# A change to a kernel

A Trainium2 kernel in raw Bass. Each change is traced through the code before it is run; then its result is given, and at the end why.

## The inputs

The reference program's inputs, by name, type and shape:

~~~text
x: float32 [16, 56, 128]
ctx_1024: float32 [16, 1500, 128]
mask_BxS2_bk0: bool [16, 1500]
mask_BxS_bk0: bool [16, 56]
g_xattn: float32 [2]
g_ffn: float32 [2]
L0_xattn_Wq: float32 [128, 1024]
L0_xattn_Wkv: float32 [128, 2048]
L0_xattn_Wout: float32 [1024, 128]
L0_xattn_bout: float32 [128]
L0_ffn_input_ids: int32 [2, 64]
L0_ffn_gate_w: float32 [16, 128]
L0_ffn_gate_b: float32 [16]
L0_ffn_w13: float32 [16, 128, 128]
L0_ffn_w2: float32 [16, 128, 64]
L0_ffn_w13_s: float32 [128, 128]
L0_ffn_w2_s: float32 [128, 64]
L1_xattn_Wq: float32 [128, 128]
L1_xattn_Wk: float32 [128, 128]
L1_xattn_Wv: float32 [128, 128]
L1_xattn_gru_wih: float32 [384, 128]
L1_xattn_gru_whh: float32 [384, 128]
L1_xattn_gru_bih: float32 [384]
L1_xattn_gru_bhh: float32 [384]
L1_xattn_slot_norm_w: float32 [128]
L1_xattn_input_norm_w: float32 [128]
L1_ffn_gate_w: float32 [128, 32]
L1_ffn_gate_b: float32 [32]
L1_ffn_w1: float32 [32, 128, 512]
L1_ffn_b1: float32 [32, 512]
L1_ffn_w2: float32 [32, 512, 128]
L1_ffn_b2: float32 [32, 128]
~~~

## The kernel

This version passes the check below. Parts that the changes do not touch are left out, as marked.

~~~python
from contextlib import ExitStack
import concourse.bass as bass
from concourse import mybir
F32 = mybir.dt.float32
BF16 = mybir.dt.bfloat16
I32 = mybir.dt.int32
U32 = mybir.dt.uint32
U8 = mybir.dt.uint8
ALU = mybir.AluOpType
ACT = mybir.ActivationFunctionType
AX = mybir.AxisListType
B, S, D, M = 16, 56, 128, 1500
T = B * S
HALF = T // 2
NT = T // 128
H, DH = 16, 64
QT = 128 // H
TILES = S // QT
BT = B * TILES
KB, KN = 4, M // 4
KP, KC = 125, 3
ITEMS = BT * KB
BIG = 1e30
NOTHING = BT
UNUSED = BT + 1
KEY_BUFS = 4
AHEAD = 2
E0, F0, TOP0, ROUTE = 16, 64, 4, 2.5
PAIRS = E0 // 2
PARTS = 96
CP, CC = 125, 12
GB = 8
GROUPS = B // GB
QB = GB // 2
QS = QB * S
ITERS = 3
HB = 2 * QB
CH = CC // 2
PHASES = 2 * ITERS
KW = 129
WIDE = 96
E1, F1, TOP1, CAP = 32, 512, 2, 68
FC = F1 // 128
SLOTS = E1 * CAP
ST = SLOTS // 128
YC = (ST + 3) // 4
TRASH = SLOTS
EARLY = 8
def build_program(nc, t):
    with ExitStack() as ctx:
        def sb(name, shape, dt=F32):
            return ctx.enter_context(nc.sbuf_tensor(name, shape, dt))
        def sem(name):
            return ctx.enter_context(nc.semaphore(name))
        mean_w = sb("mean_w", [128, 128])
        ones = sb("ones", [128, 128])
        ones_b = sb("ones_b", [128, 128], BF16)
        ident = sb("ident", [128, 128])
        before = sb("before", [128, 128])
        before_b = sb("before_b", [128, 128], BF16)
        iota_e = sb("iota_e", [128, E1])
        eps_ln = sb("eps_ln", [128, 1])
        eps_rms = sb("eps_rms", [128, 1])
        mean_rows = sb("mean_rows", [B, 128])
        gates_in = sb("gates_in", [128, 4])
        gates = sb("gates", [128, 4])
        bout = sb("bout", [128, 1])
        xT = sb("xT", [128, T])
        xln = sb("xln", [128, T])
        ln_tiles = sb("ln_tiles", [128, 3 * T])
        cen, sq, rstd = (ln_tiles[:, k * T:(k + 1) * T] for k in range(3))
        ln_s = sb("ln_s", [128, NT])
        folded = sb("folded", [128, 2 * H * 128])
        G = folded[:, 0:H * 128].rearrange("p (h j) -> p h j", h=H)
        MO = folded[:, H * 128:].rearrange("p (h j) -> p h j", h=H)
        MS = sb("MS", [128, 128])
# ... lines 77 to 155 left out
        def carve(n, where="region"):
            tile = {"region": region, "work": work, "early": early, "early_rest": early_rest}[where]
            used[where] += n
            assert used[where] <= tile.shape[1]
            return tile[:, used[where] - n:used[where]]
# ... lines 161 to 183 left out
        P = [carve(KN, "work") for _ in range(2)]
        PT = carve(KC * 128, "work").rearrange("p (c r) -> p c r", c=KC)
# ... lines 186 to 201 left out
        A = [carve(CC * S, "work").rearrange("p (c s) -> p c s", c=CC) for _ in range(2)]
        UnN = carve(QB * 128, "work").rearrange("p (s d) -> p s d", s=QB)
        slots_x = carve(2 * QS, "work").rearrange("p (a s) -> p a s", a=2)
        qT_all = carve(2 * (QS + WIDE - S), "work")
# ... lines 206 to 220 left out
        ps = ctx.enter_context(nc.psum_tensor("ps", [128, 8, 512], F32))
# ... lines 222 to 322 left out
        a_att = sem("a_att")
        u_mm = sem("u_mm")
        z_add = sem("z_add")
        z_rec = sem("z_rec")
# ... lines 327 to 358 left out
        def half(h):
            return slice(h * HALF, (h + 1) * HALF)
        def bcast(ap, n):
            return ap.unsqueeze(len(ap.shape)).to_broadcast([*ap.shape, n])
        def over_tiles(ap):
            return ap.unsqueeze(1).to_broadcast([ap.shape[0], NT, ap.shape[1]])
        def phases(eng, phase):
            for g in range(GROUPS):
                phase(g, 0, g * PHASES)
                with eng.Fori(0, ITERS - 1) as it:
                    for w in (1, 2):
                        phase(g, w, eng.snap(it * 2 + (g * PHASES + w)))
                phase(g, PHASES - 1, g * PHASES + PHASES - 1)
        def quad(g, k):
            return slice((g * 2 + k) * QS, (g * 2 + k + 1) * QS)
        def slot_rows_after(c):
            return (min((c + 1) * 512, SLOTS) - 1) // (4 * CAP) * 4 + 3
        def expert_rows_after(c):
            return 4 * c - 6
        def loads_next(g, w):
            return w == 0 or (w == PHASES - 1 and g + 1 < GROUPS)
        def prepares(g, w):
            return w < PHASES - 1 or g + 1 < GROUPS
        @block.sync
        def _(sp):
            sp.dma_start(xT[:, :], t["xT"]).then_inc(ld_x, 16)
            ctx_b = t["ctx"].rearrange("b (p c) d -> b p (c d)", p=CP)
            def load_batch(dst, b, done):
                for p0, p1 in ((0, 112), (112, CP)):
                    sp.dma_start(dst[p0:p1, :], ctx_b[bass.ds(b, 1), p0:p1, :].rearrange("a p c -> (a p) c")).then_inc(done, 16)
# ... lines 389 to 396 left out
            sp.dma_start(qm8[:, :], t["q_mask"]).then_inc(ld_mask, 16)
            for k in range(2, KEY_BUFS):
                load_batch(mctx[k], k, ld_mctx[k])
            small = [(gates_in[:, 0:2], t["g_xattn"].to_broadcast([128, 2])),
                     (gates_in[:, 2:4], t["g_ffn"].to_broadcast([128, 2])),
                     (bout[:, :], t["bout"]), (gw0[:, :], t["gw0"]), (gb0[:, :], t["gb0"].to_broadcast([128, E0])),
                     (ws[:, :], t["ws"]), (w2s[:, :], t["w2s"]), (wq1[:, :], t["wq1"]), (wk1[:, :], t["wk1"]),
                     (wv1[:, :], t["wv1"]), (wih[:, :], t["wih"]), (whh[:, :], t["whh"]), (bih[:, :], t["bih"]),
                     (bhh[:, :], t["bhh"]), (wslot[:, :], t["wslot"]), (wkey[:, :], t["wkey"]), (gw1[:, :], t["gw1"]),
                     (gb1[:, :], t["gb1"].to_broadcast([128, E1])), (b1T[:, :, :], t["b1T"]), (b2T[:, :], t["b2T"])]
            assert len(small) == SMALL
            for dst, src in small:
                sp.dma_start(dst, src).then_inc(ld_small, 16)
            with sp.Fori(1, B // KEY_BUFS) as i:
                for k in range(KEY_BUFS):
                    sp.wait_ge(key_sq, i * KEY_BUFS + (k - KEY_BUFS + 1))
                    sp.wait_ge(key_add, i * KEY_BUFS + (k - KEY_BUFS + 1))
                    load_batch(mctx[k], i * KEY_BUFS + k, ld_mctx[k])
            sp.wait_ge(items_ok, 1)
            n = sp.value_load(item_n[0:1, 0:1], min_val=1, max_val=ITEMS)
            def load_item(j, k):
                blk = sp.value_load(item_blk[0:1, bass.ds(j, 1)], min_val=0, max_val=B * KB - 1)
                sp.wait_ge(s_mm, j + 1)
                sp.dma_start(ictxT[k], t["ctxT_blk"][bass.ds(blk, 1), :, :].rearrange("a p c -> (a p) c")).then_inc(ld_itemT[k], 16)
                sp.dma_start(mask_row[k][0:1, 0:KN], t["kv_blk"][bass.ds(blk, 1), :]).then_inc(ld_itemT[k], 16)
            with sp.Fori(0, (n + 1) // 2) as i:
                for k in range(2):
                    load_item(sp.snap(i * 2 + k), k)
            for k in range(AHEAD):
                load_item(sp.snap((n + 1) // 2 * 2 + k), k)
            sp.wait_ge(ld_item[0], (n + 1) // 2 * 16 + 16)
            sp.wait_ge(y_mm, 2)
            for g in range(GROUPS):
                for s in range(GB):
                    if g:
                        sp.wait_ge(u_mm, (g * PHASES - 2) * QB + s + 1)
                    for p0, p1 in ((0, 112), (112, CP)):
                        sp.dma_start(keys[p0:p1, s, :, 0:128],
                                     ctx_b[g * GB + s, p0:p1, :].rearrange("p (c d) -> p c d", c=CC)).then_inc(ld_keys[s], 16)
                    sp.dma_start(keysT[:, s, :], t["ctxT"][g * GB + s]).then_inc(ld_keys[s], 16)
            sp.wait_ge(u_mm, GROUPS * PHASES * QB)
            for e in range(0, E1 - EARLY, 4):
                sp.dma_start(late_w[:, e:e + 4, :], t["w12"][:, EARLY + e:EARLY + e + 4, :]).then_inc(ld_late[e // 4], 16)
            sp.wait_ge(st_xe, 16 * TOP1 * NT)
            for part, (j0, j1) in enumerate(((0, 8), (8, ST))):
                sp.dma_start(xe[:, j0:j1, :], xe_dram[j0 * 128:j1 * 128, :].rearrange("(n p) d -> p n d", p=128)).then_inc(ld_xe[part], 16)
            for c in range(YC):
                sp.wait_ge(yt_ev, c + 1)
                j0, j1 = 4 * c, min(4 * c + 4, ST)
                sp.dma_start(ys_dram[j0 * 128:j1 * 128, :].rearrange("(n p) d -> p n d", p=128), ysr[:, j0:j1, :]).then_inc(st_ys, 16)
            for j0, j1 in ((0, 4), (4, NT)):
                sp.wait_ge(out_s, 2 * j1)
                sp.dma_start(t["out"].rearrange("(n p) d -> p n d", p=128)[:, j0:j1, :], xtok[:, j0:j1, :]).then_inc(st_out, 16)
            sp.wait_ge(st_out, 32)
        @block.gpsimd
        def _(gp):
            gp.memset(mean_w[:, :], 1.0 / D).then_inc(const, 1)
            gp.memset(ones[:, :], 1.0).then_inc(const, 1)
            gp.memset(ones_b[:, :], 1.0).then_inc(const, 1)
            gp.memset(eps_ln[:, :], 1e-5).then_inc(const, 1)
            gp.memset(eps_rms[:, :], 1e-6).then_inc(const, 1)
            gp.memset(key_sel[:, :, :], 0.0).then_inc(const, 1)
            gp.memset(ident[:, :], 0.0).then_inc(const, 1)
            gp.wait_ge(const, 7)
            gp.affine_select(out=ident[:, :], in_=ident[:, :], compare_op=ALU.not_equal, fill=1.0, base=0,
                             pattern=[[-1, 128]], channel_multiplier=1).then_inc(const, 1)
            gp.affine_select(out=before[:, :], in_=ones[:, :], compare_op=ALU.is_gt, fill=0.0, base=0,
                             pattern=[[1, 128]], channel_multiplier=-1).then_inc(const, 1)
            gp.affine_select(out=bstep[:, :], in_=ones[:BT, 0:TILES - 1], compare_op=ALU.is_ge, fill=0.0,
                             base=-B, pattern=[[-B, TILES - 1]], channel_multiplier=1).then_inc(const, 1)
            gp.affine_select(out=key_sel[:, :, :], in_=key_sel[:, :, :], compare_op=ALU.not_equal, fill=1.0 / M,
                             base=0, pattern=[[1, B], [-1, B]], channel_multiplier=0).then_inc(const, 1)
            gp.iota(iota_e[:, :], pattern=[[1, E1]], base=0, channel_multiplier=0,
                    allow_small_or_imprecise_dtypes=True).then_inc(const, 1)
            gp.iota(iota_r, pattern=[[1, ITEMS]], base=0, channel_multiplier=0,
                    allow_small_or_imprecise_dtypes=True).then_inc(const, 1)
# ... lines 473 to 498 left out
                    gp.tensor_tensor(padd[k % 2][:CP, :], padd6[:CP, 0:CC // 4 * 128], padd6[:CP, CC // 4 * 128:], ALU.add).then_inc(key_add3, 1)
            gp.wait_ge(key_sq, B)
            gp.wait_ge(key_sum, B + 2)
            gp.wait_ge(plan_list, 1)
            gp.dma_start(w13, t["w13"]).then_inc(ld_ffn0, 16)
            gp.dma_start(w2p, t["w2p"]).then_inc(ld_ffn0, 16)
            gp.wait_ge(items_ok, 1)
            gp.wait_ge(qa_ev, 2 * H)
            n = gp.value_load(item_n[0:1, 0:1], min_val=1, max_val=ITEMS)
            def item_queries(j, k, loads):
                bt = gp.value_load(item_bt[0:1, bass.ds(j, 1)], min_val=0, max_val=BT)
                gp.wait_ge(ld_itemT[k], loads)
                gp.wait_ge(s_mm, j + 1)
                gp.tensor_copy(Qk[k].rearrange("p (h q) -> p h q", h=H), tilesT[:, :, bass.ds(bt * QT, QT)])
                gp.tensor_scalar(mask_b[k][0:1, 0:KN], mask_row[k][0:1, 0:KN], -1.0, BIG, ALU.add, ALU.mult).then_inc(q_tile, 1)
            for k in range(AHEAD):
                item_queries(k, k, 32)
            with gp.Fori(0, (n + 1) // 2) as i:
                for k in range(2):
                    item_queries(gp.snap(i * 2 + (k + AHEAD)), k, i * 32 + 64)
            gp.tensor_copy(ident_b, ident[:, :]).then_inc(pair_ok, 1)
            gp.memset(parts, 0.0).then_inc(pair_ok, 1)
            gp.memset(pair_sel, 0.0).then_inc(pair_ok, 1)
            gp.wait_ge(pair_ok, 3)
            for r in range(0, PARTS, 32):
                rows = pair_sel[r:r + E0].rearrange("p e (a i) -> p e a i", a=2)
                gp.affine_select(out=rows, in_=rows, compare_op=ALU.not_equal, fill=1.0, base=0,
                                 pattern=[[-2, PAIRS], [-1, 2], [0, F0]], channel_multiplier=1).then_inc(pair_ok, 1)
            gp.wait_ge(pair_ok, 6)
            gp.wait_ge(y_mm, 2)
            gp.memset(qT_all, 0.0).then_inc(q_pad, 1)
            gp.wait_ge(rk_sd, 1)
            def key_rms(g):
                for s in range(GB):
                    if g:
                        gp.wait_ge(u_mm, (g * PHASES - 2) * QB + s + 1)
                    gp.tensor_copy(keys[:, s, :, 128:KW], rms[:, g * GB + s, :].unsqueeze(2)).then_inc(key_col, 1)
            def slot_squares(u, k):
                gp.wait_ge(sl_ok, u + 1)
                gp.tensor_tensor(sq1, slots_x[:, k, :], slots_x[:, k, :], ALU.mult).then_inc(q_sq, 1)
            key_rms(0)
            gp.wait_ge(x_new, 4)
            gp.dma_start(early_w[:, :, :], t["w12"][:, 0:EARLY, :]).then_inc(ld_early, 16)
            slot_squares(0, 0)
            def phase(g, w, u):
                if prepares(g, w):
                    slot_squares(u + 1, 1 - w % 2)
                if w == PHASES - 1 and g + 1 < GROUPS:
                    key_rms(g + 1)
            phases(gp, phase)
            gp.wait_ge(ln_out, 8)
            gp.memset(xeT[:, SLOTS:], 0.0).then_inc(wide_ok, 1)
            for k in range(2):
                gp.memset(hT[k][:, FC * CAP:], 0.0).then_inc(wide_ok, 1)
            gp.wait_ge(slot_ok, 2)
            gp.wait_ge(tok_ev, 4)
            for k in range(TOP1):
                for j in range(NT):
                    gp.indirect_dma_start(xe_dram, bass.IndirectOffsetOnAxis(ap=sidx[:, k, j:j + 1].bitcast(U32), axis=0),
                                          xtok[:, j, :], None).then_inc(st_xe, 16)
            gp.wait_ge(st_ys, 16 * YC)
            for j in range(NT):
                for k in range(TOP1):
                    gp.indirect_dma_start(yg[:, k, j * 128:(j + 1) * 128], None, ys_dram,
                                          bass.IndirectOffsetOnAxis(ap=gidx[:, k, j:j + 1].bitcast(U32), axis=0)).then_inc(ld_yg[j // 2], 16)
        @block.scalar
        def _(act):
            def ln(k):
                for h in range(2):
                    act.wait_ge(ln_cent, 2 * k + h + 1)
                    act.activation(sq[:, half(h)], cen[:, half(h)], ACT.Square).then_inc(ln_sq, 1)
                act.wait_ge(ln_var, k + 1)
                act.activation(ln_s[:, :], ps[:, 2, 0:NT], ACT.Sqrt, bias=eps_ln[:, :]).then_inc(ln_sd, 1)
# ... lines 572 to 574 left out
            def squares(i, k, b):
                act.wait_ge(ld_mctx[k], i * 32 + 32)
                act.wait_ge(key_ss, b + 1)
                act.activation(msq[k % 2][:CP, :], mctx[k][:CP, :], ACT.Square).then_inc(key_sq, 1)
# ... lines 579 to 585 left out
            def head_queries(b):
                for h in range(2):
                    act.wait_ge(qa_mm, b * 2 + (h + 1))
                    act.copy(tilesT[:, bass.ds(b, 1), half(h)], ps[:, h, 0:HALF].unsqueeze(1)).then_inc(qa_ev, 1)
# ... lines 590 to 599 left out
            def probabilities(j, k):
                act.wait_ge(m_neg, j + 1)
                act.activation(rescale[:, bass.ds(j, 1)], m_before[:, k:k + 1], ACT.Exp, bias=m_minus[:, k:k + 1])
                act.activation(P[k], ps[:, k, 0:KN], ACT.Exp, bias=m_minus[:, k:k + 1],
                               accum_out=l_block[:, bass.ds(j, 1)]).then_inc(p_exp, 1)
            def keep_result(j):
                dst = act.value_load(item_dst[0:1, bass.ds(j, 1)], min_val=0, max_val=UNUSED)
                act.wait_ge(ot_mm, j + 1)
                act.copy(tilesT[:, :, bass.ds(dst * QT, QT)], ps[:, 4, 0:128].rearrange("p (h q) -> p h q", h=H)).then_inc(ot_ev, 1)
            def load_rows(j, k):
                blk = act.value_load(item_blk[0:1, bass.ds(j, 1)], min_val=0, max_val=B * KB - 1)
                act.dma_start(ictx[k][:KP, :, :], t["ctx_blk"][bass.ds(blk, 1), :, :].rearrange("a (p c) d -> (a p) c d", c=KC)).then_inc(ld_item[k], 16)
            act.wait_ge(items_ok, 1)
            n = act.value_load(item_n[0:1, 0:1], min_val=1, max_val=ITEMS)
            load_rows(0, 0)
            for k in range(AHEAD):
                probabilities(k, k)
            with act.Fori(0, (n + 1) // 2) as i:
                for k in range(2):
                    j = act.snap(i * 2 + k)
                    act.wait_ge(pt_mm, j + 1)
                    act.wait_ge(o_mm, j + 2)
                    act.copy(PT[:KP].rearrange("p c r -> p (c r)"), ps[:KP, 2, 0:KC * 128]).then_inc(pt_ev, 1)
                    load_rows(j + 1, 1 - k)
                    probabilities(j + AHEAD, k)
                    keep_result(j)
            keep_result(act.snap((n + 1) // 2 * 2))
            act.wait_ge(key_ss, B + 2)
            act.activation(rms[:, :, :], sumsq[:, :, :], ACT.Sqrt, bias=eps_rms[:CP, :], scale=1.0 / D).then_inc(rk_sd, 1)
            ln(1)
            act.wait_ge(lg0_mm, 1)
            act.activation(sc0[:, :, :].rearrange("p n e -> p (n e)"), ps[:, 4, 0:NT * E0], ACT.Sigmoid).then_inc(sc0_ok, 1)
            for j in range(2 * (PAIRS + 1)):
                p = 128 if j // 2 < PAIRS else F0
                act.wait_ge(e0_mm, j + 1)
                if j >= 2:
                    act.wait_ge(e0_up, j - 1)
                act.activation(sg[j % 2][:p, :], ps[:p, 2 * (j % 2), 0:HALF], ACT.Silu).then_inc(e0_act, 1)
            act.wait_ge(g1_mm, 2)
            act.copy(G1[:, :], ps[:, 6, 0:128]).then_inc(g1_ev, 1)
            act.copy(F1w[:, :], ps[:, 7, 0:3 * D]).then_inc(g1_ev, 1)
            ln(2)
            def exponentials(g, k, u, m):
                (s, h), a, b = divmod(m, 2), m // 2 % 2, g * GB + k * QB + m // 2
                act.wait_ge(a_neg, u * HB + (m + 1))
                if not isinstance(u, int) or u * QB + s >= 2:
                    act.wait_ge(u_mm, u * QB + (s - 1))
                for c in range(CH):
                    q = h * CH + c
                    i = act.activation(A[a][:CP, q, :], ps[:CP, 2 + 2 * a + h, c * S:(c + 1) * S], ACT.Exp,
                                       bias=nb[:, a, q:q + 1], scale=rkey[:, b, q:q + 1], accum_out=sm[:, a, q:q + 1])
                i.then_inc(a_exp, 1)
            def gates_of(v):
                act.wait_ge(gate_mm, v + 1)
                act.activation(rt, ps[:, 0, 0:QS], ACT.Tanh, bias=hb[:, 0:1], scale=0.5).then_inc(gru_t, 1)
                act.activation(zt, ps[:, 0, QS:2 * QS], ACT.Tanh, bias=hb[:, 1:2], scale=0.5).then_inc(gru_t, 1)
                act.wait_ge(gru_v, v * 2 + 2)
                act.activation(nt, tmp, ACT.Tanh, bias=bih[:, 2:3]).then_inc(gru_n, 1)
            def slot_rms(u):
                act.wait_ge(q_var, u + 1)
                act.activation(rstd1, ps[:, 0, 0:QS], ACT.Sqrt, bias=eps_rms[:, :]).then_inc(q_sd, 1)
            slot_rms(0)
            exponentials(0, 0, 0, 0)
            exponentials(0, 0, 0, 1)
            def phase(g, w, u):
                k = w % 2
                for m in range(HB):
                    if m + 2 < HB:
                        exponentials(g, k, u, m + 2)
                    elif prepares(g, w):
                        exponentials(g + w // (PHASES - 1), 1 - k, u + 1, m + 2 - HB)
                    if m == 0 and (g, w) != (0, 0):
                        gates_of(u - 1)
                    if m == 2 and prepares(g, w):
                        slot_rms(u + 1)
            phases(act, phase)
            gates_of(GROUPS * PHASES - 1)
            ln(3)
            act.wait_ge(rt1, 3)
            act.activation(pr, lg, ACT.Exp).then_inc(rt1_exp, 1)
            for c in range(4):
                act.wait_ge(tok_mm, c + 1)
                j0, j1 = ((0, 4), (4, NT))[c % 2]
                dst = (xtok, rtok)[c // 2][:, j0:j1, :].rearrange("p n d -> p (n d)")
                act.copy(dst, ps[:, 4 + c, 0:(j1 - j0) * 128]).then_inc(tok_ev, 1)
            def expert_rows(c):
                w = min(512, SLOTS - 512 * c)
                act.wait_ge(xe_mm, c + 1)
                act.copy(xeT[:, 512 * c:512 * c + w], ps[:, 4 + c % 2, 0:w]).then_inc(xe_ev, 1)
            expert_rows(0)
            expert_rows(1)
            def slot_rows(c):
                j0, j1 = 4 * c, min(4 * c + 4, ST)
                act.wait_ge(yt_mm, c + 1)
                act.copy(ysr[:, j0:j1, :].rearrange("p n d -> p (n d)"), ps[:, 6 + c % 2, 0:(j1 - j0) * 128]).then_inc(yt_ev, 1)
            for e in range(E1):
                act.wait_ge(h_b, e + 1)
                if e >= 2:
                    act.wait_ge(ye_mm, e - 1)
                act.activation(hT[e % 2][:, 0:FC * CAP], hx[e % 2].rearrange("p c n -> p (c n)"), ACT.Gelu).then_inc(h_ok, 1)
                for c in range(2, YC):
                    if expert_rows_after(c) + 1 == e:
                        expert_rows(c)
                for c in range(YC):
                    if slot_rows_after(c) + 2 == e:
                        slot_rows(c)
# ... lines 706 to 709 left out
        def _(v):
# ... lines 711 to 724 left out
            def chain(signal):
                count = [0]
                def step(ins, wait=True):
                    count[0] += 1
                    ins.then_inc(signal, 1)
                    if wait:
                        v.wait_ge(signal, count[0])
                step.count = count
                return step
# ... lines 734 to 743 left out
            def key_squares(b, k):
                v.wait_ge(key_sq, b + 1)
                v.tensor_reduce(sumsq[:, bass.ds(b, 1), :], msq[k][:CP, :].rearrange("p (a c d) -> p a c d", a=1, d=D),
                                AX.X, ALU.add).then_inc(key_ss, 1)
# ... lines 748 to 807 left out
            def block_maximum(j, k):
                v.wait_ge(s_mm, j + 3)
                v.scalar_tensor_tensor(m_before[:, k:k + 1], m_run[:, :], not_first[:, bass.ds(j, 1)],
                                       first_neg[:, bass.ds(j, 1)], ALU.mult, ALU.add).then_inc(m_prev, 1)
                v.tensor_reduce(m_block[:, k:k + 1], ps[:, k, 0:KN], AX.X, ALU.max).then_inc(s_max, 1)
                v.wait_ge(m_prev, j + 1)
                v.wait_ge(s_max, j + 1)
                v.tensor_tensor(m_run[:, :], m_block[:, k:k + 1], m_before[:, k:k + 1], ALU.max).then_inc(m_new, 1)
                v.wait_ge(m_new, j + 1)
                v.tensor_scalar(m_minus[:, k:k + 1], m_run[:, :], -1.0, None, ALU.mult).then_inc(m_neg, 1)
            def accumulate(j):
                v.wait_ge(p_exp, j + 1)
                v.scalar_tensor_tensor(l_run[:, :], l_run[:, :], rescale[:, bass.ds(j, 1)], l_block[:, bass.ds(j, 1)],
                                       ALU.mult, ALU.add).then_inc(l_ok, 1)
                v.wait_ge(l_ok, j + 1)
                v.reciprocal(l_inv[:, :], l_run[:, :]).then_inc(rl_ok, 1)
                v.wait_ge(o_mm, j + 3)
                v.scalar_tensor_tensor(acc, acc, rescale[:, bass.ds(j, 1)], ps[:, 3, 0:128],
                                       ALU.mult, ALU.add).then_inc(acc_ok, 1)
                v.wait_ge(acc_ok, j + 1)
                v.wait_ge(rl_ok, j + 1)
                v.tensor_scalar(On, acc, l_inv[:, :], None, ALU.mult).then_inc(on_ok, 1)
# ... lines 830 to 894 left out
                if j >= 2:
                    v.wait_ge(e0_y, j - 1)
                v.tensor_tensor(hh[j % 2][:p, :], sg[j % 2][:p, :], ps[:p, 2 * (j % 2) + 1, 0:HALF], ALU.mult).then_inc(e0_up, 1)
                v.wait_ge(e0_up, j + 1)
                if j // 2 < PAIRS:
                    v.wait_ge(e0_share, j + 1)
                    v.tensor_tensor(hh[j % 2], hh[j % 2], ps[:, 6 + j % 2, 0:HALF], ALU.mult).then_inc(e0_h, 1)
            v.wait_ge(e0_y, 2 * (PAIRS + 1))
            for h in range(2):
                v.scalar_tensor_tensor(xT[:, half(h)], ps[:, 4 + h, 0:HALF], gates[:, 2:3], xT[:, half(h)],
                                       ALU.mult, ALU.add).then_inc(x_new, 1)
            v.wait_ge(x_new, 4)
            ln(2)
            v.wait_ge(rk_ok, 1)
            v.wait_ge(ln_out, 6)
            v.wait_ge(hb_ok, 3)
            def maxima(g, k, u, m):
                (s, h), a, b, n = divmod(m, 2), m // 2 % 2, g * GB + k * QB + m // 2, u * HB + m
                c = slice(h * CH, (h + 1) * CH)
                v.wait_ge(a_mm, n + 1)
                v.tensor_reduce(mx[:, a, c], ps[:CP, 2 + 2 * a + h, 0:CH * S].rearrange("p (c s) -> p c s", s=S),
                                AX.X, ALU.max).then_inc(a_max, 1)
                v.wait_ge(a_max, n + 1)
                v.scalar_tensor_tensor(nb[:, a, c], mx[:, a, c], -1.0, rkey[:, b, c], ALU.mult, ALU.mult).then_inc(a_neg, 1)
            def attention(g, k, u, m):
                (s, h), a, b, n = divmod(m, 2), m // 2 % 2, g * GB + k * QB + m // 2, u * HB + m
                c = slice(h * CH, (h + 1) * CH)
                v.wait_ge(a_exp, n + 1)
                v.reciprocal(rs[:, a, c], sm[:, a, c]).then_inc(a_rec, 1)
                v.wait_ge(a_rec, n + 1)
                v.tensor_tensor(rs[:, a, c], rs[:, a, c], rkey[:, b, c], ALU.mult).then_inc(a_w, 1)
                v.wait_ge(a_w, n + 1)
                v.tensor_tensor(A[a][:CP, c, :], A[a][:CP, c, :], bcast(rs[:, a, c], S), ALU.mult).then_inc(a_att, 1)
            def update(u, s):
                n, a = u * QB + s, s % 2
                v.wait_ge(u_mm, n + 1)
                v.tensor_scalar(zr[:, a, :], ps[:S, 6 + a, 128:KW], 1e-6, None, ALU.add).then_inc(z_add, 1)
                v.wait_ge(z_add, n + 1)
                v.reciprocal(zr[:, a, :], zr[:, a, :]).then_inc(z_rec, 1)
                v.wait_ge(z_rec, n + 1)
                v.tensor_scalar(UnN[:S, s, :], ps[:S, 6 + a, 0:128], zr[:, a, :], None, ALU.mult).then_inc(un_ok, 1)
            def gru_inputs(v_):
                v.wait_ge(ut_mm, v_ + 1)
                v.tensor_scalar(Un, ps[:, 1, 0:QS], wkey[:, 0:1], None, ALU.mult).then_inc(u_ok, 1)
                v.tensor_scalar(hn, ps[:, 1, QS:2 * QS], bhh[:, 2:3], None, ALU.add).then_inc(hn_ok, 1)
            def gru_candidate(v_):
                v.wait_ge(hn_ok, v_ + 1)
                v.wait_ge(gru_t, v_ * 2 + 2)
                v.scalar_tensor_tensor(tmp, rt, 1.0, hn, ALU.add, ALU.mult).then_inc(gru_v, 1)
                v.wait_ge(gru_v, v_ * 2 + 1)
                v.scalar_tensor_tensor(tmp, tmp, 0.5, ps[:, 1, 0:QS], ALU.mult, ALU.add).then_inc(gru_v, 1)
            def gru_slots_new(v_, k, dst):
                v.wait_ge(gru_n, v_ + 1)
                v.tensor_tensor(rt, slots_x[:, k, :], nt, ALU.subtract).then_inc(gru_new, 1)
                v.wait_ge(gru_new, v_ * 2 + 1)
                v.scalar_tensor_tensor(rt, zt, 1.0, rt, ALU.add, ALU.mult).then_inc(gru_new, 1)
                v.wait_ge(gru_new, v_ * 2 + 2)
                return v.scalar_tensor_tensor(dst, rt, 0.5, nt, ALU.mult, ALU.add)
            def finish(v_, g, k):
                gru_slots_new(v_, k, tmp).then_inc(gru_last, 1)
                v.wait_ge(gru_last, g * 2 + k + 1)
                v.scalar_tensor_tensor(xT[:, quad(g, k)], tmp, gates[:, 1:2], xT[:, quad(g, k)], ALU.mult, ALU.add).then_inc(x_new, 1)
            def slot_norm(u, k):
                v.wait_ge(q_sd, u + 1)
                v.reciprocal(rstd1, rstd1).then_inc(q_rec, 1)
                v.wait_ge(q_rec, u + 1)
                v.scalar_tensor_tensor(sn, slots_x[:, k, :], wslot[:, 0:1], rstd1, ALU.mult, ALU.mult).then_inc(q_sn, 1)
            def queries(u, k):
                v.wait_ge(q_mm, u + 1)
                v.tensor_scalar(qT[:, k, 0:QS], ps[:, 1, 0:QS], wkey_s[:, :], None, ALU.mult).then_inc(q_ok, 1)
            v.tensor_copy(slots_x[:, 0, :], xln[:, quad(0, 0)]).then_inc(sl_ok, 1)
            v.wait_ge(sl_ok, 1)
            slot_norm(0, 0)
            v.wait_ge(q_pad, 1)
            queries(0, 0)
            maxima(0, 0, 0, 0)
            maxima(0, 0, 0, 1)
            attention(0, 0, 0, 0)
            def phase(g, w, u):
                k = w % 2
                gru = (g, w) != (0, 0)
                for m in range(HB):
                    if m == 0 and gru:
                        update(u - 1, QB - 1)
                        gru_inputs(u - 1)
                    if m + 2 < HB:
                        maxima(g, k, u, m + 2)
                    elif prepares(g, w):
                        maxima(g + w // (PHASES - 1), 1 - k, u + 1, m + 2 - HB)
                    if m == 5 and prepares(g, w):
                        queries(u + 1, 1 - k)
                    if m + 1 < HB:
                        attention(g, k, u, m + 1)
                    elif prepares(g, w):
                        attention(g + w // (PHASES - 1), 1 - k, u + 1, 0)
                    if m == 0 and gru:
                        gru_candidate(u - 1)
                    if m == 1:
                        if w in (0, PHASES - 1):
                            if gru:
                                finish(u - 1, g - (w == 0), 1 - k)
                            if loads_next(g, w):
                                v.tensor_copy(slots_x[:, 1 - k, :], xln[:, quad(g + (w > 0), 1 - k)]).then_inc(sl_ok, 1)
                        else:
                            gru_slots_new(u - 1, 1 - k, slots_x[:, 1 - k, :]).then_inc(sl_ok, 1)
                    if m in (2, 4, 6):
                        update(u, m // 2 - 1)
                    if m == 3 and prepares(g, w):
                        v.wait_ge(sl_ok, u + 2)
                        slot_norm(u + 1, 1 - k)
            phases(v, phase)
            last = GROUPS * PHASES - 1
            update(last, QB - 1)
            gru_inputs(last)
            gru_candidate(last)
            finish(last, GROUPS - 1, 1)
            v.wait_ge(x_new, 4 + 2 * GROUPS)
            ln(3)
            step = chain(rt1)
            v.wait_ge(lg1_mm, 1)
            logits = ps[:, 0, 0:NT * E1].rearrange("p (n e) -> p n e", n=NT)
            step(v.tensor_tensor(lg, logits, over_tiles(gb1[:, :]), ALU.add))
            step(v.tensor_reduce(r1[:, :], lg, AX.X, ALU.max))
            step(v.tensor_tensor(lg, lg, bcast(r1[:, :], E1), ALU.subtract))
            v.wait_ge(rt1_exp, 1)
            step(v.tensor_reduce(r2[:, :], pr, AX.X, ALU.add))
            step(v.reciprocal(r2[:, :], r2[:, :]))
            step(v.tensor_tensor(pr, pr, bcast(r2[:, :], E1), ALU.mult))
            for j in range(NT):
                step(v.max(top8[:, j, :], pr[:, j, :]), wait=j == NT - 1)
            for j in range(NT):
# ... lines 1026 to 1070 left out
        def _(pe):
            def ln(k):
                for h in range(2):
                    if k:
                        pe.wait_ge(x_new, 4 + 2 * GROUPS if k == 3 else 2 * k - 1 + h)
                    pe.matmul(ps[:, h, 0:HALF], mean_w[:, :], xT[:, half(h)], start=True, stop=True).then_inc(ln_mean, 1)
                for j in range(NT):
# ... lines 1078 to 1123 left out
            def item_scores(j, k, loads):
                pe.wait_ge(ld_itemT[k], loads)
                pe.wait_ge(q_tile, j + 1)
                pe.matmul(ps[:, k, 0:KN], Qk[k], ictxT[k], start=True, stop=False)
                pe.matmul(ps[:, k, 0:KN], ones_b[0:1, :], mask_b[k][0:1, 0:KN], start=False, stop=True).then_inc(s_mm, 1)
            def transpose_result(j):
                pe.wait_ge(on_ok, j + 1)
                pe.wait_ge(ot_ev, j + 1)
                pe.matmul(ps[:, 4, 0:128], On, ident[:, :], start=True, stop=True).then_inc(ot_mm, 1)
# ... lines 1133 to 1174 left out
            def hidden(j):
                pair, h = divmod(j, 2)
                p = 128 if pair < PAIRS else F0
                if j >= 2:
                    pe.wait_ge(e0_up, j - 1)
                for g in range(2):
                    w = w13[:, g, pair * 2 * F0:(pair + 1) * 2 * F0] if pair < PAIRS else ws[:, g * F0:(g + 1) * F0]
                    mm = pe.matmul(ps[:p, 2 * (j % 2) + g, 0:HALF], w, xln[:, half(h)], start=True, stop=True)
                mm.then_inc(e0_mm, 1)
            def shares(j):
                pair, h = divmod(j, 2)
                if pair < PAIRS:
                    if j >= 2:
                        pe.wait_ge(e0_h, j - 1)
                    pe.matmul(ps[:, 6 + j % 2, 0:HALF], pair_sel[:PARTS, pair, :], combT[:PARTS, half(h)],
                              start=True, stop=True).then_inc(e0_share, 1)
# ... lines 1191 to 1203 left out
            def down(j):
                pair, h = divmod(j, 2)
                if pair < PAIRS:
                    pe.wait_ge(e0_h, j + 1)
                else:
                    pe.wait_ge(e0_up, j + 1)
                w, x = (w2p[:, pair, :], hh[j % 2]) if pair < PAIRS else (w2s[:, :], hh[j % 2][:F0, :])
                pe.matmul(ps[:, 4 + h, 0:HALF], w, x, start=(pair == 0), stop=(pair == PAIRS),
                          skip_group_check=True).then_inc(e0_y, 1)
            last = 2 * (PAIRS + 1)
            for j in range(last):
                if j + 1 < last:
                    if j:
                        hidden(j + 1)
                    shares(j + 1)
                down(j)
            pe.wait_ge(e0_h, 2 * PAIRS)
            pe.matmul(ps[:, 6, 0:128], wq1[:, :], wk1[:, :], start=True, stop=True).then_inc(g1_mm, 1)
            pe.matmul(ps[:, 7, 0:3 * D], wv1[:, :], wih[:, :], start=True, stop=True).then_inc(g1_mm, 1)
            ln(2)
            pe.wait_ge(g1_ev, 2)
            def scores(g, k, u, m):
                (s, h), a, n = divmod(m, 2), m // 2 % 2, u * HB + m
                pe.wait_ge(q_ok, u + 1)
                pe.wait_ge(ld_keys[k * QB + s], (g + 1) * 48)
                if not isinstance(n, int) or n >= 4:
                    pe.wait_ge(a_exp, n - 3)
                for c in range(CH):
                    mm = pe.matmul(ps[:CP, 2 + 2 * a + h, c * S:c * S + WIDE],
                                   keysT[:, k * QB + s, :].rearrange("p (m c) -> p c m", c=CC)[:, h * CH + c, :],
                                   qT[:, k, s * S:s * S + WIDE], start=True, stop=True)
                mm.then_inc(a_mm, 1)
            def update(g, k, u, m):
                (s, h), a, n = divmod(m, 2), m // 2 % 2, u * QB + m // 2
                pe.wait_ge(a_att, u * HB + (m + 1))
                if h == 0:
                    pe.wait_ge(key_col, g * GB + k * QB + s + 1)
                    if not isinstance(n, int) or n >= 2:
                        pe.wait_ge(un_ok, n - 1)
                for c in range(h * CH, (h + 1) * CH):
                    mm = pe.matmul(ps[:S, 6 + a, 0:KW], A[a][:CP, c, :], keys[:, k * QB + s, c, :],
                                   start=(c == 0), stop=(c == CC - 1), skip_group_check=True)
                if h == 1:
                    mm.then_inc(u_mm, 1)
            def gru_start(v_, k):
                if not isinstance(v_, int) or v_ > 0:
                    pe.wait_ge(gru_v, v_ * 2)
                for gate in range(2):
                    pe.matmul(ps[:, 0, gate * QS:(gate + 1) * QS], whh[:, gate * D:(gate + 1) * D],
                              slots_x[:, k, :], start=(gate == 0), stop=False, skip_group_check=True)
                pe.matmul(ps[:, 1, QS:2 * QS], whh[:, 2 * D:3 * D], slots_x[:, k, :], start=True, stop=True)
                pe.wait_ge(un_ok, (v_ + 1) * QB)
                for s in range(QB):
                    mm = pe.matmul(ps[:, 1, s * S:(s + 1) * S], UnN[:S, s, :], ident[:S, 0:S], start=True, stop=True)
                mm.then_inc(ut_mm, 1)
            def gru_gates(v_):
                pe.wait_ge(u_ok, v_ + 1)
                for gate in range(2):
                    pe.matmul(ps[:, 0, gate * QS:(gate + 1) * QS], F1w[:, gate * D:(gate + 1) * D], Un,
                              start=False, stop=True, skip_group_check=True)
                pe.wait_ge(hn_ok, v_ + 1)
                pe.matmul(ps[:, 1, 0:QS], F1w[:, 2 * D:3 * D], Un, start=True, stop=True).then_inc(gate_mm, 1)
            def slot_var(u):
                pe.wait_ge(q_sq, u + 1)
                pe.matmul(ps[:, 0, 0:QS], mean_w[:, :], sq1, start=True, stop=True).then_inc(q_var, 1)
            def queries(u):
                pe.wait_ge(q_sn, u + 1)
                pe.matmul(ps[:, 1, 0:QS], G1[:, :], sn, start=True, stop=True).then_inc(q_mm, 1)
            slot_var(0)
            queries(0)
            scores(0, 0, 0, 0)
            scores(0, 0, 0, 1)
            def phase(g, w, u):
                k = w % 2
                gru = (g, w) != (0, 0)
                for m in range(HB):
                    if m == 0 and gru:
                        gru_start(u - 1, 1 - k)
                    if m + 2 < HB:
                        scores(g, k, u, m + 2)
                    elif prepares(g, w):
                        scores(g + w // (PHASES - 1), 1 - k, u + 1, m + 2 - HB)
                    if m == 0 and gru:
                        gru_gates(u - 1)
                    if m == 3 and prepares(g, w):
                        slot_var(u + 1)
                    if m == 5 and prepares(g, w):
                        queries(u + 1)
                    update(g, k, u, m)
            phases(pe, phase)
            gru_start(GROUPS * PHASES - 1, 1)
            gru_gates(GROUPS * PHASES - 1)
            ln(3)
            pe.wait_ge(ln_out, 8)
            for j in range(NT):
                mm = pe.matmul(ps[:, 0, j * E1:(j + 1) * E1], xln[:, j * 128:(j + 1) * 128], gw1[:, :], start=True, stop=True)
            mm.then_inc(lg1_mm, 1)
            for c in range(4):
                src = (xln, xT)[c // 2]
                j0, j1 = ((0, 4), (4, NT))[c % 2]
                for j in range(j0, j1):
                    mm = pe.transpose(ps[:, 4 + c, (j - j0) * 128:(j - j0 + 1) * 128], src[:, j * 128:(j + 1) * 128], ident[:, :])
                mm.then_inc(tok_mm, 1)
            pe.wait_ge(rt1_hot, 1)
            for j in range(NT):
                for i in range(j + 1):
                    mm = pe.matmul(ps[:, 1, j * E1:(j + 1) * E1], before_b[:, :] if i == j else ones_b[:, :],
                                   ohb[:, i, :], start=(i == 0), stop=(i == j))
            mm.then_inc(pos_mm, 1)
            pe.wait_ge(tok_ev, 4)
            def expert_rows(c):
                pe.wait_ge(ld_xe[c // 2 and 1], 16)
                if c >= 2:
                    pe.wait_ge(xe_ev, c - 1)
                for j in range(4 * c, min(4 * c + 4, ST)):
                    mm = pe.transpose(ps[:, 4 + c % 2, j % 4 * 128:(j % 4 + 1) * 128], xe[:, j, :], ident[:, :])
                mm.then_inc(xe_mm, 1)
            expert_rows(0)
            expert_rows(1)
            def weights(e):
                return early_w[:, e, :] if e < EARLY else late_w[:, e - EARLY, :]
            def hidden(e):
                if e == 0:
                    pe.wait_ge(ld_early, 16)
                    pe.wait_ge(wide_ok, 3)
                if e >= EARLY and (e - EARLY) % 4 == 0:
                    pe.wait_ge(ld_late[(e - EARLY) // 4], 16)
                pe.wait_ge(xe_ev, min(YC, (e * CAP + WIDE - 1) // 512 + 1))
# ... lines 1332 to 1337 left out
            def result(e):
                g = e // 4
                if e % 4 == 0 and g >= 2:
                    pe.wait_ge(ye_ok, g - 1)
                pe.wait_ge(h_ok, e + 1)
                for c in range(FC):
                    mm = pe.matmul(ps[:, 2 + g % 2, e % 4 * CAP:e % 4 * CAP + WIDE], weights(e)[:, F1 + c * 128:F1 + (c + 1) * 128],
                                   hT[e % 2][:, c * CAP:c * CAP + WIDE], start=(c == 0), stop=(c == FC - 1))
                mm.then_inc(ye_mm, 1)
            def slot_rows(c):
                pe.wait_ge(ye_ok, slot_rows_after(c) // 4 + 1)
                if c >= 2:
                    pe.wait_ge(yt_ev, c - 1)
                for j in range(4 * c, min(4 * c + 4, ST)):
                    mm = pe.transpose(ps[:, 6 + c % 2, j % 4 * 128:(j % 4 + 1) * 128], ysT[:, j * 128:(j + 1) * 128], ident[:, :])
                mm.then_inc(yt_mm, 1)
            hidden(0)
            for e in range(E1):
                if e + 1 < E1 and e % 4 != 3:
                    hidden(e + 1)
                result(e)
                if e + 1 < E1 and e % 4 == 3:
                    hidden(e + 1)
                for c in range(2, YC):
# ... lines 1362 to 1369 left out
SMALL = 20
CONSTS = 27
PLAN_LISTS = 34
def kernel(**inputs):
# ... lines 1374 to 1378 left out
    def heads(w):
        return w.T.reshape(H // 2, 2 * DH, D).transpose(1, 0, 2)
# ... lines 1381 to 1423 left out
    tensors = {k: nc.dram_tensor(f"in_{k}", v.shape, U8 if v.dtype == bool else _mybir.dt.from_np(v.dtype),
                                 kind="ExternalInput").ap()
               for k, v in arrays.items()}
    tensors["xe_scratch"] = nc.dram_tensor("xe_scratch", (SLOTS + TOP1 * T, D), _mybir.dt.float32).ap()
    tensors["ys_scratch"] = nc.dram_tensor("ys_scratch", (SLOTS, D), _mybir.dt.float32).ap()
    tensors["out"] = nc.dram_tensor("out_x", (T, D), _mybir.dt.float32, kind="ExternalOutput").ap()
# ... lines 1430 to 1433 left out
~~~

## The check

Each version is built for the chip and then run in the instruction-level simulator with its race detector on. The run must end, and the outputs must be finite and agree with the reference within bounds. A version can fail by a data race, a semaphore race, a deadlock, NaN or inf, wrong values, a read of memory that it has not written, or a refusal by the build. The simulator fills memory that was never written with NaN and refuses most reads of bytes that still belong to an earlier tile.

## Change 1, to the kernel above

~~~diff
--- before.py
+++ after.py
@@ -36,6 +36,7 @@
 ITERS = 3
 HB = 2 * QB
 CH = CC // 2
+LOOK = 3
 PHASES = 2 * ITERS
 KW = 129
 WIDE = 96
@@ -429,12 +430,12 @@
             for g in range(GROUPS):
                 for s in range(GB):
                     if g:
-                        sp.wait_ge(u_mm, (g * PHASES - 2) * QB + s + 1)
+                        sp.wait_ge(u_mm, (g * PHASES - 2) * HB + 2 * s + 2)
                     for p0, p1 in ((0, 112), (112, CP)):
                         sp.dma_start(keys[p0:p1, s, :, 0:128],
                                      ctx_b[g * GB + s, p0:p1, :].rearrange("p (c d) -> p c d", c=CC)).then_inc(ld_keys[s], 16)
                     sp.dma_start(keysT[:, s, :], t["ctxT"][g * GB + s]).then_inc(ld_keys[s], 16)
-            sp.wait_ge(u_mm, GROUPS * PHASES * QB)
+            sp.wait_ge(u_mm, GROUPS * PHASES * HB)
             for e in range(0, E1 - EARLY, 4):
                 sp.dma_start(late_w[:, e:e + 4, :], t["w12"][:, EARLY + e:EARLY + e + 4, :]).then_inc(ld_late[e // 4], 16)
             sp.wait_ge(st_xe, 16 * TOP1 * NT)
@@ -531,7 +532,7 @@
             def key_rms(g):
                 for s in range(GB):
                     if g:
-                        gp.wait_ge(u_mm, (g * PHASES - 2) * QB + s + 1)
+                        gp.wait_ge(u_mm, (g * PHASES - 2) * HB + 2 * s + 2)
                     gp.tensor_copy(keys[:, s, :, 128:KW], rms[:, g * GB + s, :].unsqueeze(2)).then_inc(key_col, 1)
             def slot_squares(u, k):
                 gp.wait_ge(sl_ok, u + 1)
@@ -642,8 +643,8 @@
             def exponentials(g, k, u, m):
                 (s, h), a, b = divmod(m, 2), m // 2 % 2, g * GB + k * QB + m // 2
                 act.wait_ge(a_neg, u * HB + (m + 1))
-                if not isinstance(u, int) or u * QB + s >= 2:
-                    act.wait_ge(u_mm, u * QB + (s - 1))
+                if not isinstance(u, int) or u * HB + m >= 4:
+                    act.wait_ge(u_mm, u * HB + (m - 3))
                 for c in range(CH):
                     q = h * CH + c
                     i = act.activation(A[a][:CP, q, :], ps[:CP, 2 + 2 * a + h, c * S:(c + 1) * S], ACT.Exp,
@@ -659,15 +660,15 @@
                 act.wait_ge(q_var, u + 1)
                 act.activation(rstd1, ps[:, 0, 0:QS], ACT.Sqrt, bias=eps_rms[:, :]).then_inc(q_sd, 1)
             slot_rms(0)
-            exponentials(0, 0, 0, 0)
-            exponentials(0, 0, 0, 1)
+            for m in range(LOOK):
+                exponentials(0, 0, 0, m)
             def phase(g, w, u):
                 k = w % 2
                 for m in range(HB):
-                    if m + 2 < HB:
-                        exponentials(g, k, u, m + 2)
+                    if m + LOOK < HB:
+                        exponentials(g, k, u, m + LOOK)
                     elif prepares(g, w):
-                        exponentials(g + w // (PHASES - 1), 1 - k, u + 1, m + 2 - HB)
+                        exponentials(g + w // (PHASES - 1), 1 - k, u + 1, m + LOOK - HB)
                     if m == 0 and (g, w) != (0, 0):
                         gates_of(u - 1)
                     if m == 2 and prepares(g, w):
@@ -927,7 +928,7 @@
                 v.tensor_tensor(A[a][:CP, c, :], A[a][:CP, c, :], bcast(rs[:, a, c], S), ALU.mult).then_inc(a_att, 1)
             def update(u, s):
                 n, a = u * QB + s, s % 2
-                v.wait_ge(u_mm, n + 1)
+                v.wait_ge(u_mm, u * HB + (2 * s + 2))
                 v.tensor_scalar(zr[:, a, :], ps[:S, 6 + a, 128:KW], 1e-6, None, ALU.add).then_inc(z_add, 1)
                 v.wait_ge(z_add, n + 1)
                 v.reciprocal(zr[:, a, :], zr[:, a, :]).then_inc(z_rec, 1)
@@ -967,8 +968,8 @@
             slot_norm(0, 0)
             v.wait_ge(q_pad, 1)
             queries(0, 0)
-            maxima(0, 0, 0, 0)
-            maxima(0, 0, 0, 1)
+            for m in range(LOOK):
+                maxima(0, 0, 0, m)
             attention(0, 0, 0, 0)
             def phase(g, w, u):
                 k = w % 2
@@ -977,16 +978,16 @@
                     if m == 0 and gru:
                         update(u - 1, QB - 1)
                         gru_inputs(u - 1)
-                    if m + 2 < HB:
-                        maxima(g, k, u, m + 2)
-                    elif prepares(g, w):
-                        maxima(g + w // (PHASES - 1), 1 - k, u + 1, m + 2 - HB)
-                    if m == 5 and prepares(g, w):
-                        queries(u + 1, 1 - k)
                     if m + 1 < HB:
                         attention(g, k, u, m + 1)
                     elif prepares(g, w):
                         attention(g + w // (PHASES - 1), 1 - k, u + 1, 0)
+                    if m + LOOK < HB:
+                        maxima(g, k, u, m + LOOK)
+                    elif prepares(g, w):
+                        maxima(g + w // (PHASES - 1), 1 - k, u + 1, m + LOOK - HB)
+                    if m == 4 and prepares(g, w):
+                        queries(u + 1, 1 - k)
                     if m == 0 and gru:
                         gru_candidate(u - 1)
                     if m == 1:
@@ -1243,8 +1244,7 @@
                 for c in range(h * CH, (h + 1) * CH):
                     mm = pe.matmul(ps[:S, 6 + a, 0:KW], A[a][:CP, c, :], keys[:, k * QB + s, c, :],
                                    start=(c == 0), stop=(c == CC - 1), skip_group_check=True)
-                if h == 1:
-                    mm.then_inc(u_mm, 1)
+                mm.then_inc(u_mm, 1)
             def gru_start(v_, k):
                 if not isinstance(v_, int) or v_ > 0:
                     pe.wait_ge(gru_v, v_ * 2)
@@ -1271,23 +1271,23 @@
                 pe.matmul(ps[:, 1, 0:QS], G1[:, :], sn, start=True, stop=True).then_inc(q_mm, 1)
             slot_var(0)
             queries(0)
-            scores(0, 0, 0, 0)
-            scores(0, 0, 0, 1)
+            for m in range(LOOK):
+                scores(0, 0, 0, m)
             def phase(g, w, u):
                 k = w % 2
                 gru = (g, w) != (0, 0)
                 for m in range(HB):
                     if m == 0 and gru:
                         gru_start(u - 1, 1 - k)
-                    if m + 2 < HB:
-                        scores(g, k, u, m + 2)
+                    if m + LOOK < HB:
+                        scores(g, k, u, m + LOOK)
                     elif prepares(g, w):
-                        scores(g + w // (PHASES - 1), 1 - k, u + 1, m + 2 - HB)
+                        scores(g + w // (PHASES - 1), 1 - k, u + 1, m + LOOK - HB)
                     if m == 0 and gru:
                         gru_gates(u - 1)
                     if m == 3 and prepares(g, w):
                         slot_var(u + 1)
-                    if m == 5 and prepares(g, w):
+                    if m == 4 and prepares(g, w):
                         queries(u + 1)
                     update(g, k, u, m)
             phases(pe, phase)
~~~

### Trace

1. The diff, in order.
 - A constant `LOOK = 3`.
 - sync: the key reload wait and the final `u_mm` wait, rescaled from QB to HB counts.
 - gpsimd: `key_rms` rescaled, guarding `keys` column 128.
 - scalar: the `exponentials` wait on `u_mm` becomes n-3 with n = u*HB+m; it touches `A`, `sm` and banks 2 to 5. The prologue is 3 long and the lookahead is 3.
 - vector: the `update` wait becomes `u * HB + (2 * s + 2)` (banks 6, 7). Prologue of 3, `attention` now before `maxima`, `queries` at m == 4.
 - tensor: `mm.then_inc(u_mm, 1)` on both halves, prologue and lookahead of 3, `queries` at m == 4 (bank 1).

2. Do all printed `u_mm` waits match the new rate? One phase now gives 8 increments. For g=1, s=0 the wait is 4*8+2 = 34: slot 0 of phase 4 ends with half index 1, count 34. For s=4 it is 32+10 = 42, which is phase 5, half index 1. For s=7 it is 48, the end of phase 5. The end wait is 2*6*8 = 96, the total. Vector's u=0, s=0 waits 2; u=11, s=3 waits 88+8 = 96. The rates agree. Whether a left-out line also waits on `u_mm` cannot be seen.

3. Can an early half increment meet a wait meant for a whole slot? All increments come from one engine, and the Trainium skill's TensorE page says that matmuls complete in program order. Count 2s+2 therefore includes c=0 to 11 of slot s. An odd count only releases scalar, which needs only half a slot.

4. `A` reuse. Half n lies in `A[a]` columns h*6 to h*6+5, reused every 4 halves. `exponentials` n waits `u_mm` >= n-3, so half n-4 has been read. At n=4 the value is 1: `update` 0 is done, and half 0 of `A[0]` is free. PE may still read half 1 of `A[0]`, but those are c 6 to 11, while the write covers c 0 to 5. At n=11 the value is 8. Inside Fori u is at least 1, so the smallest target is 8-3 = 5, not negative. The int guard `u * HB + m >= 4` skips n=0 to 3, which have no earlier user.

5. Small tiles, also period 4. `sm` of n-4 is read by `reciprocal`; `a_rec`, `a_w`, then `a_att` follow, PE waits `a_att` before `u_mm`, and scalar waits `u_mm`: closed. `nb` written by `maxima` n: it waits `a_mm` n+1, PE waited `a_exp` >= n-3, so `exponentials` n-4 has read it. `mx` has the same chain, through `a_neg`. `rs` written by `attention` n waits `a_exp` n+1, behind `u_mm` n-3 and `a_att` n-3: ordered.

6. Score banks 2 to 5 with three halves ahead. Score n goes to bank 2+n%4. At PE step m it is n=m+3 and waits `a_exp` >= m, so the old bank user m-1 is finished by scalar, and by vector before it through `a_neg`. The last write reaches column 5*56+96 = 376, inside 512. Four banks hold three halves ahead plus the one being finished; no bank is shared.

7. Banks 6 and 7. PE's h == 0 step waits `un_ok` n-1 in slots; for slot 2 this is 1, from vector `update(u, 0)` at m=2. Vector there waits `u_mm` u*8+2, given at PE m=1. No circle and no overlap, since `un_ok` follows both reads: the `zr` read is ordered by `z_add`.

8. Bank 1 with `queries` moved to m=4. Its former reader is `gru_candidate` at vector m=0. PE `queries` waits `q_sn`; vector's `slot_norm` at m=3 comes after waits on `gru_n`, which scalar issues after `gru_v`*2+2. That read is complete. In the other direction, `gru_start(u)` writes banks 0 and 1 in the next phase. PE scores at m=5, 6, 7 wait `q_ok` u+2, which follows vector's bank 1 read; `q_sn` behind it followed `q_sd`, scalar's bank 0 read. Ordered.

9. Is `qT` written before it is used, and not too early? The score for the next phase's half 0 is issued at PE m=5 and waits `q_ok` >= u+2; vector's `queries` stands at m=4. Buffer 1-k was last read by scores of phase u-1, issued on PE before `queries(u+1)`, whose `q_mm` vector waits on. Closed.

10. Deadlock, first trips. PE: scores 0, 1, 2, then 3, `update` 0. Vector: maxima 0, 1, 2, attention 0, attention 1, maxima 3. Scalar: exp 0, 1, 2, exp 3 (no `u_mm` wait), exp 4 (wait 1). `update` 0 needs `a_att` 1, already reachable. Exp 3 needs `a_neg` 4, after attention 1, which needs only exp 1. The swapped vector order closes no circle.

11. Deadlock, middle. Vector m=3: attention 4 (exp 4, scalar m=1), maxima 6 (PE m=3), `slot_norm` needs `q_sd`. Scalar m=2: exp 5 needs `a_neg` 6 from vector m=2, then `slot_rms` needs `q_var`. PE m=3: score 6, then `slot_var`, whose `q_sq` comes from `sl_ok` at vector m=1. Vector m=4: attention 5 uses exp 5, issued before `slot_rms`; maxima 7 needs score 7; `queries` needs `q_mm`. PE m=4: score 7, then `queries` after `q_sn`. PE's `update` 3 before it needs `a_att` 4 from vector m=2. All edges point backward.

12. Phase boundary. Scalar exp 11 waits `u_mm` u*8 and `a_neg` of half 3. Vector m=0: `update(u-1, 3)` needs the last `update` (its `a_att` at vector m=6), then `gru_inputs` needs `ut_mm`, which PE gives in `gru_start` before score 3. Then attention 1 uses exp 1 from scalar m=6, and maxima 3 uses score 3. Scalar then reaches `gates_of`, needing `gate_mm` from PE after score 3. `gru_candidate` comes after maxima 3, so it does not block it.

13. Group boundary. At w=5, m=5 PE scores slot 0 of group 1 and waits `ld_keys[0]` >= 96. Sync needs `u_mm` 34 for it, passed in phase 4. At m=7 slot 1 needs 36, also passed. `keysT` of a slot was read by scores before that slot's `update`, so the reload is late enough. Gpsimd's `key_rms(1)` ends at 48, reached without its own `key_col` 9 to 16, first needed in phase 6. In the last phase `prepares` is false on all engines, so the extra halves at m=5 to 7 are skipped alike and scores end at 95.

14. Legality. No new operand shape or tile; `LOOK` is an integer, and each local `m` is passed as an argument. No space changes.

15. The riskiest access is scalar's write into half an `A` tile while PE reads the other half. `act.wait_ge(u_mm, u * HB + (m - 3))`, with the increment now on each half, closes it. No printed line yields a fault; the forecast is a pass.

Verdict before the run: it passes the check (chance of passing: 93 in 100).

### Result

The version passed the check.

## Why change 1 passed

A near version deadlocked:

~~~text
DeadlockException: Deadlock detected!
simulate(): machine quiescent with 18 timeline(s) still parked — deadlock:
  core 0 I-1292: parked on SemWait { wait: SyncWait { sync_type: semaphore, id: 218, ant_name: Some("a_neg"), wait_mode: sem_ge_imm, wait_value: Some(9), wait_reg: None }, receive_overhead_ns: 4 }
  core 0 I-2703: parked on SemWait { wait: SyncWait { sync_type: semaphore, id: 216, ant_name: Some("a_mm"), wait_mode: sem_ge_imm, wait_value: Some(9), wait_reg: None }, receive_overhead_ns: 7 }
[cut]
~~~

From that version to this one:

~~~diff
--- before.py
+++ after.py
@@ -987,5 +987,5 @@
                     elif prepares(g, w):
                         maxima(g + w // (PHASES - 1), 1 - k, u + 1, m + LOOK - HB)
-                    if m == 5 and prepares(g, w):
+                    if m == 4 and prepares(g, w):
                         queries(u + 1, 1 - k)
                     if m == 0 and gru:
@@ -1288,5 +1288,5 @@
                     if m == 3 and prepares(g, w):
                         slot_var(u + 1)
-                    if m == 5 and prepares(g, w):
+                    if m == 4 and prepares(g, w):
                         queries(u + 1)
                     update(g, k, u, m)
~~~

The tightest spot is the cross-phase query chain. With `LOOK = 3`, the next phase's half 0 is scored at m = 5, since 5 + 3 - 8 = 0. `scores` first does `pe.wait_ge(q_ok, u + 1)` with its own u already the next phase. That count comes from vector's `queries`, which waits on `q_mm` from the tensor engine's `queries`. Both must therefore stand before the m = 5 score and `maxima` calls. `if m == 4 and prepares(g, w):` on both engines does this.

In the near version both stood at m = 5, after those calls. In phase 0, score 8 waits for `q_ok` 2, while the tensor engine's `queries(1)` is behind it. Vector's `maxima` for half 8 waits for `a_mm` 9 ahead of its own `queries`, and scalar's exponential for half 8 waits for `a_neg` 9. The message prints exactly those last two values. The tensor wait is likely in the cut part. Moving only one of the two would still leave a circle (not run).

The passing kernel looked two halves ahead, so half 0 was scored at m = 6 and `queries` at m = 5 was early enough. The deciding rule comes from the code: each engine's waits block its later program.

On a chip. No chip run of this version is shown, and a pass in the simulator leaves that open.

The trace in hindsight. The forecast was right. Step 9 decided it: the score for the next half 0 is "issued at PE m=5" and vector's `queries` "stands at m=4"; step 11 adds the tensor engine's `queries` at m = 4.

Step 4 is false in "Inside Fori u is at least 1, so the smallest target is 8-3 = 5". Inside the loop, phase 1 starts with half 3, so the smallest target is 8 + 3 - 3 = 8. The target 5 belongs to half 8, issued from phase 0 outside the loop. The conclusion that no target is negative stands.

The pass settles the doubt of step 2 about unseen `u_mm` waits as far as the check reaches, and the deadlock questions of steps 10 to 13. No step's finding rested on a guess.

To carry over. When a software pipeline's lookahead grows, recompute at which loop index the first item of the next phase is issued, and check on every engine that the producer of its operand stands earlier in program order than the call that waits for it.
